# Re-assignment of the three general PSUM banks among the projections, the second-norm transposes and the gate/hidden products, with matching schedule steps and waits

A Trainium2 kernel in raw Bass, reviewed for correctness before it was run.

## The reference

~~~python
import numpy as np
import jax
import jax.numpy as jnp
def _softmax(x, axis=-1):
    return jax.nn.softmax(x, axis=axis)
def _gelu(x):
    return jax.nn.gelu(x, approximate=True)
def _silu(x):
    return jax.nn.silu(x)
def _sigmoid(x):
    return jax.nn.sigmoid(x)
def _layernorm(x, axis=-1, eps=1e-05):
    m = jnp.mean(x, axis=axis, keepdims=True)
    v = jnp.var(x, axis=axis, keepdims=True)
    return (x - m) / jnp.sqrt(v + eps)
def _scatter_add(tgt, idx, src, axis=0):
    return tgt.at[idx].add(src)
def _segment_sum(src, seg, n):
    return jax.ops.segment_sum(src, seg, n)
kernel_name = 'mk_cond_seq_d2_seqx_r4_830f2a'
def setup_inputs(seed: int=0):
    np.random.seed(seed)
    _w = jnp.asarray
    def _rec_inputs():
        import jax
        import jax.numpy as jnp
        _rk = jax.random.key(seed)
        x = 7.22e-05 + 1 * jax.random.normal(jax.random.fold_in(_rk, 1), (8, 512, 256), jnp.float32)
        _lenS = 512 - jax.random.randint(jax.random.fold_in(_rk, 7), (8,), 0, max(1, 512 // 4) + 1, jnp.int32)
        _lenS2 = 512 - jax.random.randint(jax.random.fold_in(_rk, 8), (8,), 0, max(1, 512 // 4) + 1, jnp.int32)
        cond_256 = -0.0209273 + 1.04763 * jax.random.normal(jax.random.fold_in(_rk, 11), (8, 64), jnp.float32)
        return (x, cond_256)
    x, cond_256 = _rec_inputs()
    def _L0_cond_setup():
        import jax, jax.numpy as jnp
        import numpy as np
        from math import sqrt
        D_MODEL = 256
        N_HEADS = 16
        D_T = 64
        D_HID = 4 * D_MODEL
        EPS = 1e-06
        def _rmsnorm(x):
            return x * jax.lax.rsqrt(jnp.mean(x * x, axis=-1, keepdims=True) + EPS)
        def _ada_rmsnorm(x, t, gamma_w, beta_w):
            gamma = (t @ gamma_w.T)[:, None, :]
            beta = (t @ beta_w.T)[:, None, :]
            return gamma * _rmsnorm(x) + beta
        def _attention(x, W_q, W_k, W_v, W_o):
            b, l, dm = x.shape
            d_head = dm // N_HEADS
            scale = sqrt(N_HEADS / dm)
            def split(y):
                return y.reshape(b, l, N_HEADS, d_head).transpose(0, 2, 1, 3)
            q = split(x @ W_q.T)
            k = split(x @ W_k.T)
            v = split(x @ W_v.T)
            attn = jax.nn.softmax(scale * jnp.einsum('bnqd,bnkd->bnqk', q, k), axis=-1)
            o = jnp.einsum('bnqk,bnkd->bnqd', attn, v)
            o = o.transpose(0, 2, 1, 3).reshape(b, l, dm)
            return o @ W_o.T
        def _swiglu(x, gate_w, hidden_w, out_w, out_b):
            return jax.nn.silu(x @ gate_w.T) * (x @ hidden_w.T) @ out_w.T + out_b
        key = jax.random.key(seed)
        ks = jax.random.split(key, 16)
        s = 0.02
        inp = {'x': jax.random.normal(ks[0], (4, 512, D_MODEL), dtype=jnp.float32), 't': jax.random.normal(ks[1], (4, D_T), dtype=jnp.float32), 'attn_gamma_w': jax.random.normal(ks[2], (D_MODEL, D_T), dtype=jnp.float32) * s, 'attn_beta_w': jax.random.normal(ks[3], (D_MODEL, D_T), dtype=jnp.float32) * s, 'W_q': jax.random.normal(ks[4], (D_MODEL, D_MODEL), dtype=jnp.float32) * s, 'W_k': jax.random.normal(ks[5], (D_MODEL, D_MODEL), dtype=jnp.float32) * s, 'W_v': jax.random.normal(ks[6], (D_MODEL, D_MODEL), dtype=jnp.float32) * s, 'W_o': jax.random.normal(ks[7], (D_MODEL, D_MODEL), dtype=jnp.float32) * s, 'attn_alpha_w': jax.random.normal(ks[8], (D_MODEL, D_T), dtype=jnp.float32) * s, 'ffn_gamma_w': jax.random.normal(ks[9], (D_MODEL, D_T), dtype=jnp.float32) * s, 'ffn_beta_w': jax.random.normal(ks[10], (D_MODEL, D_T), dtype=jnp.float32) * s, 'gate_w': jax.random.normal(ks[11], (D_HID, D_MODEL), dtype=jnp.float32) * s, 'hidden_w': jax.random.normal(ks[12], (D_HID, D_MODEL), dtype=jnp.float32) * s, 'out_w': jax.random.normal(ks[13], (D_MODEL, D_HID), dtype=jnp.float32) * s, 'out_b': jnp.zeros((D_MODEL,), dtype=jnp.float32), 'ffn_alpha_w': jax.random.normal(ks[14], (D_MODEL, D_T), dtype=jnp.float32) * s}
        return inp
    _L0_cond_all = _L0_cond_setup()
    _L0_cond_in = {k: v for k, v in _L0_cond_all.items() if k in ('attn_gamma_w', 'attn_beta_w', 'W_q', 'W_k', 'W_v', 'W_o', 'attn_alpha_w', 'ffn_gamma_w', 'ffn_beta_w', 'gate_w', 'hidden_w', 'out_w', 'out_b', 'ffn_alpha_w')}
    del _L0_cond_all
    def _L1_cond_setup():
        import jax, jax.numpy as jnp
        import numpy as np
        EPS = 1e-06
        def act_quant(x):
            scale = 127.0 / jnp.clip(jnp.max(jnp.abs(x), axis=-1, keepdims=True), 1e-05, None)
            return jnp.clip(jnp.round(x * scale), -128.0, 127.0) / scale
        def weight_quant(w):
            scale = 1.0 / jnp.clip(jnp.mean(jnp.abs(w)), 1e-05, None)
            return jnp.clip(jnp.round(w * scale), -1.0, 1.0) / scale
        key = jax.random.key(seed)
        k0, k1, k2, k3, k4 = jax.random.split(key, 5)
        B, S, D, FF, C = (4, 1024, 256, 1024, 64)
        return {'x': jax.random.normal(k0, (B, S, D), jnp.float32), 'cond': jax.random.normal(k1, (B, C), jnp.float32), 'norm_w': jax.random.normal(k2, (D, C), jnp.float32) * 0.02, 'up_w': jax.random.normal(k3, (2 * FF, D), jnp.float32) * 0.02, 'down_w': jax.random.normal(k4, (D, FF), jnp.float32) * 0.02}
    _L1_cond_all = _L1_cond_setup()
    _L1_cond_in = {k: v for k, v in _L1_cond_all.items() if k in ('norm_w', 'up_w', 'down_w')}
    del _L1_cond_all
    return {'x': x, 'cond_256': cond_256, 'L0_cond_attn_gamma_w': _L0_cond_in['attn_gamma_w'], 'L0_cond_attn_beta_w': _L0_cond_in['attn_beta_w'], 'L0_cond_W_q': _L0_cond_in['W_q'], 'L0_cond_W_k': _L0_cond_in['W_k'], 'L0_cond_W_v': _L0_cond_in['W_v'], 'L0_cond_W_o': _L0_cond_in['W_o'], 'L0_cond_attn_alpha_w': _L0_cond_in['attn_alpha_w'], 'L0_cond_ffn_gamma_w': _L0_cond_in['ffn_gamma_w'], 'L0_cond_ffn_beta_w': _L0_cond_in['ffn_beta_w'], 'L0_cond_gate_w': _L0_cond_in['gate_w'], 'L0_cond_hidden_w': _L0_cond_in['hidden_w'], 'L0_cond_out_w': _L0_cond_in['out_w'], 'L0_cond_out_b': _L0_cond_in['out_b'], 'L0_cond_ffn_alpha_w': _L0_cond_in['ffn_alpha_w'], 'L1_cond_norm_w': _L1_cond_in['norm_w'], 'L1_cond_up_w': _L1_cond_in['up_w'], 'L1_cond_down_w': _L1_cond_in['down_w']}
def reference(x, cond_256, L0_cond_attn_gamma_w, L0_cond_attn_beta_w, L0_cond_W_q, L0_cond_W_k, L0_cond_W_v, L0_cond_W_o, L0_cond_attn_alpha_w, L0_cond_ffn_gamma_w, L0_cond_ffn_beta_w, L0_cond_gate_w, L0_cond_hidden_w, L0_cond_out_w, L0_cond_out_b, L0_cond_ffn_alpha_w, L1_cond_norm_w, L1_cond_up_w, L1_cond_down_w):
    import jax
    import jax.numpy as jnp
    def _L0_cond_ref(x, t, attn_gamma_w, attn_beta_w, W_q, W_k, W_v, W_o, attn_alpha_w, ffn_gamma_w, ffn_beta_w, gate_w, hidden_w, out_w, out_b, ffn_alpha_w):
        import jax, jax.numpy as jnp
        import numpy as np
        from math import sqrt
        D_MODEL = 256
        N_HEADS = 16
        D_T = 64
        D_HID = 4 * D_MODEL
        EPS = 1e-06
        def _rmsnorm(x):
            return x * jax.lax.rsqrt(jnp.mean(x * x, axis=-1, keepdims=True) + EPS)
        def _ada_rmsnorm(x, t, gamma_w, beta_w):
            gamma = (t @ gamma_w.T)[:, None, :]
            beta = (t @ beta_w.T)[:, None, :]
            return gamma * _rmsnorm(x) + beta
        def _attention(x, W_q, W_k, W_v, W_o):
            b, l, dm = x.shape
            d_head = dm // N_HEADS
            scale = sqrt(N_HEADS / dm)
            def split(y):
                return y.reshape(b, l, N_HEADS, d_head).transpose(0, 2, 1, 3)
            q = split(x @ W_q.T)
            k = split(x @ W_k.T)
            v = split(x @ W_v.T)
            attn = jax.nn.softmax(scale * jnp.einsum('bnqd,bnkd->bnqk', q, k), axis=-1)
            o = jnp.einsum('bnqk,bnkd->bnqd', attn, v)
            o = o.transpose(0, 2, 1, 3).reshape(b, l, dm)
            return o @ W_o.T
        def _swiglu(x, gate_w, hidden_w, out_w, out_b):
            return jax.nn.silu(x @ gate_w.T) * (x @ hidden_w.T) @ out_w.T + out_b
        a_alpha = (t @ attn_alpha_w.T)[:, None, :]
        x = x + a_alpha * _attention(_ada_rmsnorm(x, t, attn_gamma_w, attn_beta_w), W_q, W_k, W_v, W_o)
        f_alpha = (t @ ffn_alpha_w.T)[:, None, :]
        return x + f_alpha * _swiglu(_ada_rmsnorm(x, t, ffn_gamma_w, ffn_beta_w), gate_w, hidden_w, out_w, out_b)
    def _L1_cond_ref(x, cond, norm_w, up_w, down_w):
        import jax, jax.numpy as jnp
        import numpy as np
        EPS = 1e-06
        def act_quant(x):
            scale = 127.0 / jnp.clip(jnp.max(jnp.abs(x), axis=-1, keepdims=True), 1e-05, None)
            return jnp.clip(jnp.round(x * scale), -128.0, 127.0) / scale
        def weight_quant(w):
            scale = 1.0 / jnp.clip(jnp.mean(jnp.abs(w)), 1e-05, None)
            return jnp.clip(jnp.round(w * scale), -1.0, 1.0) / scale
        scale = cond @ norm_w.T + 1.0
        ms = jnp.mean(x * x, axis=-1, keepdims=True)
        h = x * (scale[:, None, :] * jax.lax.rsqrt(ms + EPS))
        u = h @ up_w.T
        val, gate = jnp.split(u, 2, axis=-1)
        h = val * jax.nn.gelu(gate, approximate=False)
        hq = h + jax.lax.stop_gradient(act_quant(h) - h)
        wq = down_w + jax.lax.stop_gradient(weight_quant(down_w) - down_w)
        y = hq @ wq.T
        return y + x
    x = _L0_cond_ref(x, cond_256, L0_cond_attn_gamma_w, L0_cond_attn_beta_w, L0_cond_W_q, L0_cond_W_k, L0_cond_W_v, L0_cond_W_o, L0_cond_attn_alpha_w, L0_cond_ffn_gamma_w, L0_cond_ffn_beta_w, L0_cond_gate_w, L0_cond_hidden_w, L0_cond_out_w, L0_cond_out_b, L0_cond_ffn_alpha_w)
    x = _L1_cond_ref(x, cond_256, L1_cond_norm_w, L1_cond_up_w, L1_cond_down_w)
    return x
_drawn_inputs = setup_inputs
def setup_inputs(seed=0):
    import zlib
    import numpy as np
    out = dict(_drawn_inputs(seed))
    spreads = {'L0_cond_out_b': (0.0, 0.1)}
    factors = {}
    for name, (base, spread) in spreads.items():
        noise = np.random.default_rng([zlib.crc32(name.encode()), seed]).standard_normal(out[name].shape)
        drawn = base * np.exp(spread * noise) if base else spread * noise
        out[name] = jnp.asarray(drawn.astype(out[name].dtype))
    for name, factor in factors.items():
        out[name] = (out[name] * factor).astype(out[name].dtype)
    return out
~~~

## The kernel before

This version passed the check below.

Parts that the change does not touch are left out, as marked.

~~~python
from contextlib import ExitStack
import concourse.bass as bass
from concourse import mybir
F32 = mybir.dt.float32
F32R = mybir.dt.float32r
F16 = mybir.dt.float16
BF16 = mybir.dt.bfloat16
ALU = mybir.AluOpType
ACT = mybir.ActivationFunctionType
AX_X = mybir.AxisListType.X
P = 128
EPS = 1e-6
QUANT_EPS = 1e-5
ROUND = 12582912.0
def build(nc, x, cond, w, out):
    B, S, D = x.shape
    C = cond.shape[1]
    F = w["gate_w"].shape[0]
    H = 16
    DH = D // H
    SCALE = (H / D) ** 0.5
    KD = D // P
    KF = F // P
    TT = S // P
    HT = P // DH
    NPART = 3
    KROWS = 6 * DH
    VW = 2 * DH
    Q_PARTS = (0, 1, 2, 0, 1, 0)
    K_PARTS = (0, 0, 0, 1, 1, 2)
    NCH = 2 * KF
    HALF = S // 2
    STEPS = 2 * H
    T_SQ1, T_XN1, T_XT1, T_H1, T_HH1, T_HL1 = 1, 2, 3, 4, 5, 5
    T_QK, T_V = (7, 8, 10, 11), (12, 13)
    T_MAX = 18
    GROUP = 4
    T_TURN = [T_MAX + 2 * GROUP * (g + 1) for g in range(H // GROUP)]
    T_ST = T_MAX + 11
    T_PV = T_ST + 2
    T_OT = T_PV + STEPS + 2
    T_OP = (T_OT + 3, T_OT + 4)
    T_SQ2, T_XN2, T_XT2, T_H2, T_HH2, T_HL2 = [T_OT + n for n in (6, 7, 8, 9, 10, 10)]
    T_GH = [T_OT + 13 + n - (n > 5) for n in range(NCH)]
    T_DOWN = [t + 2 for t in T_GH]
    T_BIAS = T_OT + 17
    Z_TERN = (18, 19, 20, 21, 22, 24, 25)
    Z_UP = 29
    Z_TILES = 30
    Z_WHOLE = (3, 13)
    assert T_DOWN[-1] + 1 < 3 * STEPS
    KT = S // P
    NP_BUF = 6
    NG = H // GROUP
    KINDS = ("attn_gamma_w", "attn_beta_w", "ffn_gamma_w", "ffn_beta_w", "norm_w", "attn_alpha_w", "ffn_alpha_w")
    NSC = 5
    NFIRST = 2
    Z_REST, Z_WEIGHTS = 14, 15
    with ExitStack() as ctx:
        def sb(name, shape, dt=F32):
            return ctx.enter_context(nc.sbuf_tensor(name, shape, dt))
        def ps(name, shape, dt=F32):
            return ctx.enter_context(nc.psum_tensor(name, shape, dt))
        def sem(name):
            return ctx.enter_context(nc.semaphore(name))
        parts_d = nc.dram_tensor("parts_d", (B, 2, NPART, D, S), BF16).ap()
        v_d = nc.dram_tensor("v_d", (B, P, TT, H, VW), F32).ap()
        shift_d = nc.dram_tensor("shift_d", (B, NPART, H * TT, P), BF16).ap()
        alpha_d = nc.dram_tensor("alpha_d", (B, 3 * D), F32).ap()
        x2_d = nc.dram_tensor("x2_d", (B, S, D), F32).ap()
# ... lines 71 to 74 left out
        wdown = sb("wdown", [P, KF, D], BF16)
        ident = sb("ident", [P, P], F32)
        ident_bf = sb("ident_bf", [P, P], BF16)
        ones = sb("ones", [P, P], F32)
# ... lines 79 to 142 left out
        x1_b = vst_all[:, TT * D:2 * TT * D].rearrange("p (t d) -> p t d", d=D)
        h32_b = qk3[:, :, :, :].rearrange("p a n t -> p (a n t)")[:, 0:2 * KD * S].bitcast(F32).rearrange("p (k t) -> p k t", k=KD)
        qi = [v3_flat.bitcast(BF16)[:, F * n:F * (n + 1)] for n in range(2)]
        qT = [v3_flat.bitcast(BF16)[:, F * (2 + n):F * (3 + n)] for n in range(2)]
        qs = sb("qs", [P, TT, 4])
        stage_q = qst[:, :, :].rearrange("p h t -> p (h t)").bitcast(F32)
        raw_qkv = stage_q[:, 0:3 * KD * D].rearrange("p (n i) -> p n i", i=D)
        raw_gh = p32_flat[:, 0:2 * KF * D].rearrange("p (n i) -> p n i", i=D)
        raw_out = p32_flat[:, 2 * KF * D:2 * KF * D + KD * F].rearrange("p (n i) -> p n i", i=F)
        core = ps("core", [P, 4, 512])
        smb = [core[:, n, :] for n in range(2)]
        stb = [core[:, 2 + n, :] for n in range(2)]
        core_flat = core[:, :, :].rearrange("p a b -> p (a b)")
        pvb = ps("pvb", [P, 512])
        gen = [ps(f"gen{i}", [P, 512]) for i in range(3)]
        xt_bank = gen[1][:, 0:KD * P]
        down_bank = gen[1][:, D:2 * D]
        qt_bank = pvb[:, :].bitcast(BF16)
        XT_BANK, QK_BANK, V_BANK, OT_BANK, OP_BANK = (2, 0), (0, 1, 1, 2), (0, 2), (0, 1), (1, 2)
        Y_BANK = 2
        wbank = gen + [pvb]
        up_bank = smb + stb
        tern_bank = [smb[n].bitcast(BF16) for n in range(2)]
        def two_banks(b, pair):
            return (0, 2) if b == B - 1 else pair
        def gh_bank(b, n):
            return gen[0] if b == B - 1 else gen[n % 2]
        qkv_bank = [smb[1], stb[0], stb[1]]
        names = """past raw_ffn_load raw_up_load raw_down_load raw_qkv_load raw_o_load cond_load cond2_load ob_load ident_set consts_set cond_t cond_tc cw_t cw_tc cw2_t cw2_tc
        tab_mm tab_copy tab2_mm tab2_copy stack_first qkv_t qkv_hi qkv_lo row_mm row_copy row_ob alpha_stored kones
        wt_t wt_hi wt_lo cur_set cur2_set
        xa_load xr_load al_load sq1 ms1 rs1 xn1 xt1 h32_1 hh1 hl1
        qk_mm qk_h qk_r qk_m qk_l v_mm v_h parts0_st parts1_st v_st stack0_ld stack1_ld v0_ld v1_ld
        smax_mm smax shift_t shift_c shift_st shift_ld
        st_mm exp_ pv_mm o_raw o_tr o_rec o_norm
        o_t oh ol oproj xt_ x1_ x1b sq2 ms2 rs2 xn2 xt2 h32_2 hh2 hl2
        gh_mm tanh_ u_ a_ ah a_lo y_mm yt x2_ x2_st
        wsum wsum_mm wq_ tern tern_t_ tern_c up_t up_hi up_lo
        x2_ld0 x2_ld1 x2_ld2 x2_ld3 xr_ld0 xr_ld1 xr_ld2 xr_ld3 out_st0 out_st1 out_st2 out_st3
        sq3 ms3 rs3 xn3 xt3 h32_3 hh3 hl3 g_mm v2_mm gelu hmul amax qscale q32_ qi_ q_t q_tc d_mm final
        """.split()
        s = {n: sem(n) for n in names}
        def need(eng, name, per, b, k):
            v = b * per + k
            if isinstance(v, int) and (v <= 0 or b >= B):
                return
            eng.wait_ge(s[name], v)
        def ring(b, m):
            return (b * STEPS + m) % NP_BUF
        def past(eng, b):
            if not isinstance(b, int):
# ... lines 194 to 197 left out
        def timeline(i, prev, here, prep):
            there = (prep, here, prev)
            def at(z, t):
                return [i + 1 - t // STEPS] if t % STEPS == z and there[t // STEPS] else []
            def stream(z, t0):
                third = next(n for n in range(3) if t0 <= z + n * STEPS < t0 + STEPS)
# ... lines 204 to 206 left out
        L_Q, L_QT, L_DOWN = 0, 1, 2
        FIRST_TILE = L_SQ3
        HALVES = [1] * (STEPS - Z_TILES) + [2 if Z_WHOLE[0] <= z < Z_WHOLE[1] else 1 for z in range(STEPS)]
# ... lines 210 to 232 left out
        WG_QKV = groups(cols(raw_qkv), 3 * KD, KD, wqkv)
        WG = (groups(cols(raw_o), KD, KD, wo)
# ... lines 235 to 237 left out
        WG_UP = groups(lambda r, k: raw_up[r // KF][:, r % KF, k * P:(k + 1) * P], 2 * KF, KD, wup)
# ... lines 239 to 242 left out
        def _(sp):
            def need_sp(name, per, b, k):
                need(sp, name, per, b, k)
                past(sp, b)
# ... lines 247 to 383 left out
        def _(pool):
            pool.memset(ident[:, :], 0.0).then_inc(s["ident_set"], 1)
            pool.memset(ident_bf[:, :], 0.0).then_inc(s["ident_set"], 1)
            pool.wait_ge(s["ident_set"], 2)
# ... lines 388 to 394 left out
            def rstd(b, i):
                need(pool, f"sq{i}", TT, b, TT)
                past(pool, b)
                st = stat[:, i % 2]
                pool.tensor_scalar(st[:, 1, :], st[:, 0, :], 1.0 / D, EPS, ALU.mult, ALU.add).then_inc(s[f"ms{i}"], 1)
                need(pool, f"ms{i}", 1, b, 1)
                pool.tensor_tensor(st[:, 2, :], st[:, 1, :], half_pow[:, :], ALU.pow).then_inc(s[f"rs{i}"], 1)
            def h_lo(b, i, h):
                for k in range(KD):
                    need(pool, f"hh{i}", KD, b, k + 1)
                    pool.tensor_tensor(h[1][:, k, :], h32[:, k, :], h[0][:, k, :].bitcast(F32), ALU.subtract).then_inc(s[f"hl{i}"], 1)
            def qk_parts(b, j):
                need(pool, "qk_m", 2 * KD, b, j + 1)
# ... lines 408 to 445 left out
            def rstd_b(b, t):
                need(pool, "sq3", TT, b, t + 1)
                past(pool, b)
                pool.tensor_scalar(stat[:, 1, 1, t:t + 1], stat[:, 1, 0, t:t + 1], 1.0 / D, EPS, ALU.mult, ALU.add).then_inc(s["ms3"], 1)
                need(pool, "ms3", TT, b, t + 1)
                pool.tensor_tensor(stat[:, 1, 2, t:t + 1], stat[:, 1, 1, t:t + 1], half_pow[:, 0:1], ALU.pow).then_inc(s["rs3"], 1)
# ... lines 452 to 455 left out
            def integers(b, t):
# ... lines 457 to 460 left out
                past(pool, b)
                pool.tensor_scalar(qi[t % 2], q32[t % 2], -ROUND, 1.0, ALU.add, ALU.mult).then_inc(s["qi_"], 1)
            def first_half(at):
                for b, t in at(L_SQ3):
# ... lines 465 to 473 left out
        def _(act):
            def split_hi(gs, t_sem, hi_sem, banks, g0=0, g1=None):
                for g in range(g0, len(gs) if g1 is None else g1):
                    act.wait_ge(s[t_sem], g + 1)
# ... lines 478 to 480 left out
            def squares(b, i, src):
                for t in range(TT):
                    act.activation(xn[:, t, :], src[:, t, :], ACT.Square, accum_out=stat[:, i % 2, 0, t:t + 1]).then_inc(s[f"sq{i}"], 1)
            def h_hi(b, i, h):
                for k in range(KD):
                    need(act, f"h32_{i}", KD, b, k + 1)
                    act.copy(h[0][:, k, :], h32[:, k, :]).then_inc(s[f"hh{i}"], 1)
            def exp(b, m):
                for k in range(2):
                    need(act, "st_mm", 2 * STEPS, b, 2 * m + k + 1)
                    if k == 0:
                        need(act, "pv_mm", NG * KT, b, (m - NP_BUF) // 2 + 1)
                    act.activation(p32[:, ring(b, m), k * S:(k + 1) * S], stb[k], ACT.Exp, scale=SCALE).then_inc(s["exp_"], 1)
            def o_out(b, g):
                need(act, "pv_mm", NG * KT, b, KT * (g + 1))
                need(act, "o_tr", NG, b, g)
                act.copy(oraw[:, :], pvb[:, :]).then_inc(s["o_raw"], 1)
            def tanh(b, n):
# ... lines 499 to 501 left out
                need(act, "u_", NCH, b, n - 1)
                act.activation(th[:, n % 2, :], gh_bank(b, n)[:, 0:HALF], ACT.Tanh, scale=0.5).then_inc(s["tanh_"], 1)
            def a_high(b, n):
                need(act, "a_", NCH, b, n + 1)
                need(act, "y_mm", NCH, b, n - 1)
                act.copy(a2[0][:, n % 2, :], a32[:, n % 2, :]).then_inc(s["ah"], 1)
            def qk_high(b, j):
                need(act, "qk_mm", 2 * KD, b, j + 1)
                need(act, f"parts{j % 2}_st", 16 * KD, b, 16 * (j // 2))
                act.copy(qk3[:, j % 2, 0, :], gen[QK_BANK[j]][:, :]).then_inc(s["qk_h"], 1)
            def v_high(b, j):
                need(act, "v_mm", TT // 2, b, j + 1)
                need(act, "v_st", 16, b, 0)
                act.copy(v3[:, 2 * j:2 * j + 2, :, 0:DH], gen[V_BANK[j]][:, :].rearrange("p (t h d) -> p t h d", t=2, h=H)).then_inc(s["v_h"], 1)
            def qk_middle(b, j):
                need(act, "qk_r", 2 * KD, b, j + 1)
                act.copy(qk3[:, j % 2, 1, :], rest[j]).then_inc(s["qk_m"], 1)
            def o_high(b):
                need(act, "gh_mm", NCH, b, 0)
                for k in range(KD):
                    need(act, "o_t", KD, b, k + 1)
                    act.copy(hs[0][:, k, :], gen[two_banks(b, OT_BANK)[k]][:, :]).then_inc(s["oh"], 1)
            def iteration(i, *there):
                at, stream = timeline(i, *there)
# ... lines 526 to 607 left out
        def _(dve):
            dve.wait_ge(s["cond_t"], 1)
            dve.tensor_copy(condT[:, :], gen[0][0:C, 0:B]).then_inc(s["cond_tc"], 1)
            dve.wait_ge(s["cw_t"], 1)
            dve.tensor_copy(a32_flat[0:C, 0:NFIRST * D], core_flat[0:C, 0:NFIRST * D]).then_inc(s["cw_tc"], 1)
            dve.wait_ge(s["tab_mm"], 1)
            nt, nf = NSC * KD, NFIRST * KD
            dve.tensor_copy(table[:, 0:nf, :].rearrange("p n b -> p (n b)"), gen[1][:, 0:nf * B]).then_inc(s["tab_copy"], 1)
            def other_tables():
                dve.wait_ge(s["cw2_t"], 1)
                dve.tensor_copy(x1_flat[0:C, 0:(NSC - NFIRST) * D], core_flat[0:C, 0:(NSC - NFIRST) * D]).then_inc(s["cw2_tc"], 1)
                dve.tensor_copy(cwT_rows, core_flat[0:C, (NSC - NFIRST) * D:(NSC - NFIRST + 2) * D]).then_inc(s["cw2_tc"], 1)
                dve.wait_ge(s["tab2_mm"], 1)
                dve.tensor_copy(table[:, nf:nt - KD, :].rearrange("p n b -> p (n b)"), gen[1][:, 0:(nt - KD - nf) * B]).then_inc(s["tab2_copy"], 1)
                dve.tensor_scalar(table[:, nt - KD:nt, :].rearrange("p n b -> p (n b)"), gen[1][:, (nt - KD - nf) * B:(nt - nf) * B], 1.0, None, ALU.add).then_inc(s["tab2_copy"], 1)
                dve.wait_ge(s["row_mm"], 1)
                dve.tensor_copy(arow[:, 0:2 * D], pvb[0:B, :]).then_inc(s["row_copy"], 1)
                dve.wait_ge(s["row_copy"], 1)
                dve.wait_ge(s["ob_load"], 16)
                dve.tensor_tensor(arow[:, 2 * D:3 * D], arow[:, D:2 * D], obrow[:, :], ALU.mult).then_inc(s["row_ob"], 1)
            def split_lo(gs, hi_sem, lo_sem, banks, g0=0, g1=None):
                for g in range(g0, len(gs) if g1 is None else g1):
                    dst = gs[g][1]
                    dve.wait_ge(s[hi_sem], g + 1)
                    dve.tensor_tensor(dst[1], banks[g % len(banks)][:, :], dst[0].bitcast(F32), ALU.subtract).then_inc(s[lo_sem], 1)
            def xnorm(b, i, src):
                need(dve, f"rs{i}", 1, b, 1)
                for t in range(TT):
                    dve.tensor_scalar(xn[:, t, :], src[:, t, :], stat[:, i % 2, 2, t:t + 1], None, ALU.mult).then_inc(s[f"xn{i}"], 1)
            def affine(b, i, gamma, beta, c):
                for k in range(KD):
                    need(dve, f"xt{i}", KD, b, k + 1)
                    scale = cur[:, c, gamma * KD + k:gamma * KD + k + 1]
                    if beta is None:
                        dve.tensor_scalar(h32[:, k, :], gen[XT_BANK[k]][:, :], scale, None, ALU.mult).then_inc(s[f"h32_{i}"], 1)
                    else:
                        dve.tensor_scalar(h32[:, k, :], gen[XT_BANK[k]][:, :], scale, cur[:, c, beta * KD + k:beta * KD + k + 1],
                                          ALU.mult, ALU.add).then_inc(s[f"h32_{i}"], 1)
            def tiles(t):
                return t.rearrange("p (t d) -> p t d", t=2)
            def scaled(name, to, src, col):
                dve.tensor_tensor(tiles(to), tiles(src[:, :]),
                                  al[:, col:col + D].unsqueeze(1).broadcast_to([P, 2, D]), ALU.mult).then_inc(s[name], 1)
            def maxima(b, n):
                need(dve, "smax_mm", 2 * STEPS, b, n + 1)
                dve.tensor_reduce(negmax[:, n // TT, n % TT:n % TT + 1], smb[n % 2], AX_X, ALU.max, negate=True).then_inc(s["smax"], 1)
            def shift_parts(b, g):
                turned = smb[0][0:GROUP * TT, 0:P]
                need(dve, "shift_t", NG, b, g + 1)
                need(dve, "shift_st", 16 * NG, b, 16 * g)
                dve.tensor_copy(shift3[:, 0, :], turned).then_inc(s["shift_c"], 1)
                need(dve, "shift_c", 4 * NG, b, 4 * g + 1)
                dve.tensor_tensor(shift32[:, :], turned, shift3[:, 0, :], ALU.subtract).then_inc(s["shift_c"], 1)
                need(dve, "shift_c", 4 * NG, b, 4 * g + 2)
                dve.tensor_copy(shift3[:, 1, :], shift32[:, :]).then_inc(s["shift_c"], 1)
                need(dve, "shift_c", 4 * NG, b, 4 * g + 3)
                dve.tensor_tensor(shift3[:, 2, :], shift32[:, :], shift3[:, 1, :], ALU.subtract).then_inc(s["shift_c"], 1)
            def heads_out(b, g):
# ... lines 666 to 672 left out
                dve.tensor_tensor(o[:, :, g * GROUP * DH:(g + 1) * GROUP * DH].rearrange("p q (h d) -> p q h d", d=DH), pv[:, :, :, 0:DH],
                                  orec[:, :, :].unsqueeze(3).broadcast_to([P, TT, GROUP, DH]), ALU.mult).then_inc(s["o_norm"], 1)
            def qk_rest(b, j):
                need(dve, "qk_h", 2 * KD, b, j + 1)
                dve.tensor_tensor(rest[j], gen[QK_BANK[j]][:, :], qk3[:, j % 2, 0, :], ALU.subtract).then_inc(s["qk_r"], 1)
            def o_low(b):
                for k in range(KD):
                    need(dve, "oh", KD, b, k + 1)
                    dve.tensor_tensor(hs[1][:, k, :], gen[two_banks(b, OT_BANK)[k]][:, :], hs[0][:, k, :].bitcast(F32), ALU.subtract).then_inc(s["ol"], 1)
            def first_residual(b, c):
                if c == 0:
# ... lines 684 to 691 left out
            def swiglu(b, n):
                need(dve, "tanh_", NCH, b, n + 1)
                dve.scalar_tensor_tensor(out=ug[:, n % 2, :], in0=th[:, n % 2, :], scalar=1.0,
                                         in1=gh_bank(b, n)[:, 0:HALF], op0=ALU.add, op1=ALU.mult).then_inc(s["u_"], 1)
                need(dve, "u_", NCH, b, n + 1)
                need(dve, "a_lo", NCH, b, n - 1)
                dve.scalar_tensor_tensor(out=a32[:, n % 2, :], in0=ug[:, n % 2, :], scalar=0.5,
                                         in1=gh_bank(b, n)[:, HALF:2 * HALF], op0=ALU.mult, op1=ALU.mult).then_inc(s["a_"], 1)
            def second_residual(b, c):
                if c == 0:
# ... lines 702 to 704 left out
                need(dve, "yt", 2, b, c + 1)
                dve.tensor_tensor(x1[:, 2 * c:2 * c + 2, :], tiles(h32[:, c, :]), x1[:, 2 * c:2 * c + 2, :], ALU.add).then_inc(s["x2_"], 1)
            def ternary_weights(step):
                if step == 0:
                    dve.wait_ge(s["raw_down_load"], 16)
                    dve.tensor_reduce(wabs[:, :], raw_down, AX_X, ALU.add, apply_absolute_value=True).then_inc(s["wsum"], 1)
                if step == 2:
                    dve.wait_ge(s["wsum_mm"], 1)
                    dve.tensor_scalar(wmean[:, :], smb[1][:, 0:1], 1.0 / (D * F), QUANT_EPS, ALU.mult, ALU.max).then_inc(s["wq_"], 1)
                    dve.wait_ge(s["wq_"], 1)
                    dve.reciprocal(winv[:, :], wmean[:, :]).then_inc(s["wq_"], 1)
                    dve.wait_ge(s["wq_"], 2)
                    dve.tensor_scalar(raw_down, raw_down, winv[:, 0:1], 1.0, ALU.mult, ALU.min).then_inc(s["wq_"], 1)
                if step == 3:
                    dve.wait_ge(s["wq_"], 3)
                    dve.tensor_scalar(raw_down, raw_down, -1.0, ROUND, ALU.max, ALU.add).then_inc(s["wq_"], 1)
                if step == 4:
                    dve.wait_ge(s["wq_"], 4)
                    dve.wait_ge(s["xt2"], KD * (B - 1))
                    dve.wait_ge(s["qk_l"], 2 * KD * B)
                    dve.tensor_scalar(tern, raw_down, ROUND, None, ALU.subtract).then_inc(s["tern"], 1)
                if step >= 5:
                    n = step - 5
# ... lines 728 to 733 left out
            def iteration(i, *there):
                at, stream = timeline(i, *there)
                for z in range(STEPS):
# ... lines 737 to 753 left out
                    for b in at(z, T_XN1):
                        if i == -1:
                            dve.wait_ge(s["tab_copy"], 1)
                            dve.tensor_copy(cur[:, 0, 0:nf].unsqueeze(2), table[:, 0:nf, bass.ds(b, 1)]).then_inc(s["cur_set"], 1)
                        else:
                            dve.tensor_copy(cur[:, 0, :].unsqueeze(2), table[:, :, bass.ds(b, 1)]).then_inc(s["cur_set"], 1)
                        xnorm(b, 1, xa)
                        if i == -1:
# ... lines 762 to 768 left out
                    for b in at(z, T_XN2):
                        dve.tensor_copy(cur[:, 1, :].unsqueeze(2), table[:, :, bass.ds(b, 1)]).then_inc(s["cur2_set"], 1)
                        xnorm(b, 2, x1)
                    for b in at(z, T_H2):
# ... lines 773 to 796 left out
            def norm_b(b, t):
                if t == 0:
                    need(dve, "h32_3", KD * TT, b, 0)
                    dve.tensor_copy(cur[:, 0, :].unsqueeze(2), table[:, :, bass.ds(b, 1)]).then_inc(s["cur_set"], 1)
                need(dve, "rs3", TT, b, t + 1)
                dve.tensor_scalar(xn_b[:, t, :], xa[:, t, :], stat[:, 1, 2, t:t + 1], None, ALU.mult).then_inc(s["xn3"], 1)
            def scale_b(b, t):
                if b == 0 and t == 0:
# ... lines 805 to 809 left out
                for k in range(KD):
                    dve.tensor_scalar(h32_b[:, k, t * P:(t + 1) * P], xt_bank[:, k * P:(k + 1) * P], cur[:, 0, 4 * KD + k:4 * KD + k + 1],
                                      None, ALU.mult).then_inc(s["h32_3"], 1)
            def h_mul(b, t, c):
                need(dve, "gelu", 2 * TT, b, 2 * t + c + 1)
                need(dve, "v2_mm", 2 * TT, b, 2 * t + c + 1)
                dve.tensor_tensor(hb[t % 2][:, c * S:(c + 1) * S], stb[c], ge[:, c, :], ALU.mult).then_inc(s["hmul"], 1)
            def quantise(b, t):
                need(dve, "hmul", 2 * TT, b, 2 * t + 2)
                q = [qs[:, t, n:n + 1] for n in range(4)]
                dve.tensor_reduce(q[0], hb[t % 2], AX_X, ALU.max, apply_absolute_value=True).then_inc(s["amax"], 1)
                need(dve, "amax", TT, b, t + 1)
                dve.tensor_scalar(q[1], q[0], QUANT_EPS, 1.0 / 127.0, ALU.max, ALU.mult).then_inc(s["qscale"], 1)
                need(dve, "qscale", 3 * TT, b, 3 * t + 1)
                dve.reciprocal(q[2], q[1]).then_inc(s["qscale"], 1)
                dve.tensor_scalar(q[3], q[1], wmean[:, 0:1], None, ALU.mult).then_inc(s["qscale"], 1)
                need(dve, "qscale", 3 * TT, b, 3 * t + 3)
                need(dve, "qi_", TT, b, t - 1)
                dve.tensor_scalar(q32[t % 2], hb[t % 2], q[2], ROUND, ALU.mult, ALU.add).then_inc(s["q32_"], 1)
            def q_copy(b, t):
                need(dve, "q_t", TT, b, t + 1)
                need(dve, "d_mm", TT, b, t - 1)
                dve.tensor_scalar(qT[t % 2], qt_bank, 127.0, -128.0, ALU.min, ALU.max).then_inc(s["q_tc"], 1)
            def finish(b, t):
# ... lines 834 to 836 left out
                dve.scalar_tensor_tensor(out=x1_b[:, t, :], in0=down_bank, scalar=qs[:, t, 3:4],
                                         in1=xr_b[:, t, :], op0=ALU.mult, op1=ALU.add).then_inc(s["final"], 1)
            def first_half(at):
                for b, t in at(L_XN3):
# ... lines 841 to 857 left out
        def _(pe):
# ... lines 859 to 864 left out
            pe.wait_ge(s["cond_load"], 16 * (1 + NFIRST))
            pe.transpose(gen[0][0:C, 0:B], condr[:, :], ident[0:B, 0:B]).then_inc(s["cond_t"], 1)
            for i in range(NFIRST):
                for k in range(KD):
# ... lines 869 to 876 left out
            last.then_inc(s["tab_mm"], 1)
            def transpose_weights(gs, t_sem, lo_sem, banks, g0=0, g1=None):
                for g in range(g0, len(gs) if g1 is None else g1):
                    if g >= len(banks):
                        pe.wait_ge(s[lo_sem], g + 1 - len(banks))
                    for i, a in enumerate(gs[g][0]):
                        last = pe.transpose(banks[g % len(banks)][:, i * P:(i + 1) * P], a, ident[:, :])
                    last.then_inc(s[t_sem], 1)
            def other_tables():
                pe.wait_ge(s["cond2_load"], 16 * (len(KINDS) - NFIRST))
                pe.wait_ge(s["qkv_lo"], len(WG_QKV))
                for i in range(len(KINDS) - NFIRST):
                    for k in range(KD):
                        last = pe.transpose(core_flat[0:C, (i * KD + k) * P:(i * KD + k + 1) * P], cw[:, NFIRST + i, k, :], ident[:, :])
                last.then_inc(s["cw2_t"], 1)
                pe.wait_ge(s["cw2_tc"], 2)
                pe.wait_ge(s["qk_r"], 2 * KD)
                for i in range(NSC - NFIRST):
                    for k in range(KD):
                        n = i * KD + k
                        last = pe.matmul(gen[1][:, n * B:(n + 1) * B], cwT_rest[:, i, k * P:(k + 1) * P], condT[:, :], start=True, stop=True)
                last.then_inc(s["tab2_mm"], 1)
                pe.matmul(pvb[0:B, :], condT[:, :], cwT_rows, start=True, stop=True).then_inc(s["row_mm"], 1)
            def other_weights(g):
                if g == 0:
                    pe.wait_ge(s["raw_o_load"], 16)
                    pe.wait_ge(s["v_h"], TT // 2)
                    pe.wait_ge(s["tab2_copy"], 2)
                    pe.wait_ge(s["row_copy"], 1)
                if g == 1:
                    pe.wait_ge(s["raw_ffn_load"], 16 * 3)
                transpose_weights(WG, "wt_t", "wt_lo", wbank, g, g + 1)
            def norm_t(b, i):
                need(pe, f"xn{i}", TT, b, TT)
                for k in range(KD):
                    for t in range(TT):
                        last = pe.transpose(gen[XT_BANK[k]][:, t * P:(t + 1) * P], xn[:, t, k * P:(k + 1) * P], ident[:, :])
                    last.then_inc(s[f"xt{i}"], 1)
            def col(pair, k, a, n):
                return [t[:, k, a:a + n] for t in pair]
            def scores_max(b, n):
                if n % (TT * HT) == 0 and (b, n) != (0, 0):
                    tile = n // (TT * HT)
                    need(pe, f"stack{tile}_ld", 192, b, 192)
                if (b, n) == (0, 0):
                    pe.wait_ge(s["stack_first"], 192)
                    pe.wait_ge(s["cw2_tc"], 2)
                if (b, n) == (0, TT * GROUP):
                    pe.wait_ge(s["stack0_ld"], 192)
                need(pe, "smax", 2 * STEPS, b, n - 1)
                h, q = n // TT, n % TT
                pe.matmul(smb[n % 2], qst[0:KROWS, h, q * P:(q + 1) * P], kst[0:KROWS, h, :], start=True, stop=True).then_inc(s["smax_mm"], 1)
            def shift_turn(b, g):
                need(pe, "smax", 2 * STEPS, b, TT * GROUP * (g + 1))
                pe.transpose(smb[0][0:GROUP * TT, 0:P], negmax[:, g * GROUP:(g + 1) * GROUP, :].rearrange("p h t -> p (h t)"), ident[:, :]).then_inc(s["shift_t"], 1)
            def scores(b, m):
                g, kt, pair = m // (2 * KT), m % (2 * KT) // 2, m % 2
# ... lines 934 to 943 left out
                    need(pe, f"v{g // 2}_ld", 16, b, 16)
                if kt == 0:
                    need(pe, "o_norm", NG, b, g)
                need(pe, "exp_", 2 * STEPS, b, 2 * m + 2)
                for j in range(GROUP):
                    last = pe.matmul(pvb[j * VW:(j + 1) * VW, :], vst[:, kt, GROUP * g + j, :],
                                     p32[:, ring(b, m - 1 + j // 2), (j % 2) * S:(j % 2 + 1) * S], start=(kt == 0), stop=(kt == KT - 1))
                last.then_inc(s["pv_mm"], 1)
            def turn_group(b, g):
                need(pe, "o_raw", NG, b, g + 1)
                for q in range(TT):
                    last = pe.transpose(pvb[:, q * P:(q + 1) * P], oraw[:, q * P:(q + 1) * P], ident[:, :])
                last.then_inc(s["o_tr"], 1)
            def project_qk(b, j):
                if j == 0:
                    need(pe, "hl1", KD, b, KD)
                    if b == 0:
                        pe.wait_ge(s["qkv_lo"], len(WG_QKV))
                for name, per, other, k in ((), (("xt_", 2, b - 2, 1),), (("qk_r", 2 * KD, b, 2),), (("h32_2", KD, b - 2, 1), ("xt_", 2, b - 2, 2)))[j]:
                    need(pe, name, per, other, k)
                col0 = ((j % 2) * KD + j // 2) * P
                exact(gen[QK_BANK[j]][:, :], [(col(wqkv, k, col0, P), col(hp, k, 0, S)) for k in range(KD)]).then_inc(s["qk_mm"], 1)
            def project_v(b, j):
                if j == 0:
                    need(pe, "h32_2", KD, b - 2, 2)
                need(pe, "qk_r", 2 * KD, b, (1, 2 * KD)[j])
                for t in range(2):
                    last = exact(gen[V_BANK[j]][:, t * D:(t + 1) * D],
                                 [(col(hp, k, (2 * j + t) * P, P), col(wqkv, k, 2 * D, D)) for k in range(KD)])
                last.then_inc(s["v_mm"], 1)
            def turn_o(b):
                need(pe, "o_norm", NG, b, NG)
                need(pe, "a_", NCH, b, 0)
                need(pe, "v_h", TT // 2, b + 1, TT // 2)
                for k in range(KD):
                    for t in range(TT):
                        last = pe.transpose(gen[two_banks(b, OT_BANK)[k]][:, t * P:(t + 1) * P], o[:, t, k * P:(k + 1) * P], ident[:, :])
                    last.then_inc(s["o_t"], 1)
            def project_o(b, c):
                if c == 0:
                    need(pe, "ol", KD, b, KD)
                if c == 1:
                    need(pe, "yt", 2, b, 0)
                    need(pe, "h32_1", KD, b + 2, 1)
                for t in range(2):
                    last = exact(gen[two_banks(b, OP_BANK)[c]][:, t * D:(t + 1) * D],
                                 [(col(oT, k, (2 * c + t) * P, P), col(wo, k, 0, D)) for k in range(KD)])
                last.then_inc(s["oproj"], 1)
            def gate_hidden(b, n):
                c, j = n // KF, n % KF
                if n == 0:
                    need(pe, "hl2", KD, b, KD)
                    need(pe, "v_h", TT // 2, b + 2, 1)
                need(pe, "a_", NCH, b, n if b == B - 1 else n - 1)
                for k2 in range(2):
                    last = exact(gh_bank(b, n)[:, k2 * HALF:(k2 + 1) * HALF],
                                 [(col(wgh, k, k2 * F + j * P, P), col(hs, k, c * HALF, HALF)) for k in range(KD)])
                last.then_inc(s["gh_mm"], 1)
            def swiglu_down(b, n):
                c, j = n // KF, n % KF
                if n == 0:
                    need(pe, "v_h", TT // 2, b + 2, 2)
                if n == KF:
                    need(pe, "yt", 2, b, 1)
                need(pe, "ah", NCH, b, n + 1)
                need(pe, "a_lo", NCH, b, n + 1)
                for t in range(2):
                    last = exact(gen[Y_BANK][:, t * D:(t + 1) * D],
                                 [([p[:, n % 2, t * P:(t + 1) * P] for p in a2], [p[:, j, :] for p in wout])],
                                 start=(j == 0 and t == 0), stop=(j == KF - 1), skip_group_check=True)
                last.then_inc(s["y_mm"], 1)
# ... lines 1015 to 1040 left out
            def iteration(i, *there):
                at, stream = timeline(i, *there)
                for z in range(STEPS):
# ... lines 1044 to 1060 left out
                            scores_max(b2, 2 * m)
                    for b, m in stream(z, T_MAX):
                        scores_max(b, 2 * m + 1)
                    for b in at(z, T_OT):
                        turn_o(b)
                    if i == -1 and z == T_XN1:
                        pe.wait_ge(s["raw_qkv_load"], 16 * 3)
                        transpose_weights(WG_QKV, "qkv_t", "qkv_lo", qkv_bank)
                    if i == 0 and z == 0:
                        pe.wait_ge(s["wt_lo"], len(WG))
                    for b in at(z, T_XT1):
                        need(pe, "v_h", TT // 2, b, 0)
                        need(pe, "yt", 2, b - 3, 2)
                        need(pe, "ol", KD, b - 2, 1)
                        norm_t(b, 1)
                    for c in range(2):
                        for b in at(z, T_OP[c]):
                            project_o(b, c)
                    for j, t in enumerate(T_QK):
                        for b in at(z, t):
                            project_qk(b, j)
                    for b in at(z, T_XT2):
                        need(pe, "qk_r", 2 * KD, b + 2, 1)
                        norm_t(b, 2)
                    for j, t in enumerate(T_V):
                        for b in at(z, t):
                            project_v(b, j)
                    if i == -1 and z == Z_REST:
                        other_tables()
                    if i == -1 and 0 <= z - Z_WEIGHTS < len(WG):
                        other_weights(z - Z_WEIGHTS)
                    for n, t in enumerate(T_GH):
                        for b in at(z, t):
                            gate_hidden(b, n)
                    for n, t in enumerate(T_DOWN):
                        for b in at(z, t):
                            swiglu_down(b, n)
                    for b, m in stream(z, T_PV + 1):
                        if m % (2 * KT) == 2 * KT - 1:
                            turn_group(b, m // (2 * KT))
                    if i == B - 1 and z in Z_TERN:
                        ternary_weights(Z_TERN.index(z))
# ... lines 1103 to 1106 left out
            def norm_t_b(b, t):
# ... lines 1108 to 1110 left out
                for k in range(KD):
                    last = pe.transpose(xt_bank[:, k * P:(k + 1) * P], xn_b[:, t, k * P:(k + 1) * P], ident[:, :])
                last.then_inc(s["xt3"], 1)
            def unit(b, t, c):
# ... lines 1115 to 1153 left out
_INS = ["x", "cond_256"] + ["L0_cond_" + n for n in _L0] + ["L1_cond_" + n for n in _L1]
def kernel(**inputs):
# ... lines 1156 to 1160 left out
    for name in _INS:
        a = _np.ascontiguousarray(inputs[name])
        arrays[f"in_{name}_dram"] = a
        aps[name] = nc.dram_tensor(f"in_{name}_dram", a.shape, mybir.dt.from_np(a.dtype), kind="ExternalInput").ap()
    out = nc.dram_tensor("out_dram", arrays["in_x_dram"].shape, F32, kind="ExternalOutput").ap()
# ... lines 1166 to 1170 left out
~~~

## The change

The change spreads the tensor engine's work for two overlapping batches more evenly over `gen[0]`, `gen[1]` and `gen[2]`. The four Q/K projections now rotate through banks 0, 1, 2, 0 and V goes to banks 1 and 2. The second normalisation's transposes use banks 0 and 1, except in the last batch. The steps `T_QK`, `T_V` and `T_XT2` onward move by one to fit, and the PE waits are rewritten for each bank's new previous user.

~~~diff
--- before.py
+++ after.py
@@ -31,17 +31,17 @@
     NCH = 2 * KF
     HALF = S // 2
     STEPS = 2 * H
     T_SQ1, T_XN1, T_XT1, T_H1, T_HH1, T_HL1 = 1, 2, 3, 4, 5, 5
-    T_QK, T_V = (7, 8, 10, 11), (12, 13)
+    T_QK, T_V = (7, 8, 10, 12), (13, 14)
     T_MAX = 18
     GROUP = 4
     T_TURN = [T_MAX + 2 * GROUP * (g + 1) for g in range(H // GROUP)]
     T_ST = T_MAX + 11
     T_PV = T_ST + 2
     T_OT = T_PV + STEPS + 2
     T_OP = (T_OT + 3, T_OT + 4)
-    T_SQ2, T_XN2, T_XT2, T_H2, T_HH2, T_HL2 = [T_OT + n for n in (6, 7, 8, 9, 10, 10)]
+    T_SQ2, T_XN2, T_XT2, T_H2, T_HH2, T_HL2 = [T_OT + n for n in (6, 7, 9, 10, 11, 11)]
     T_GH = [T_OT + 13 + n - (n > 5) for n in range(NCH)]
     T_DOWN = [t + 2 for t in T_GH]
     T_BIAS = T_OT + 17
     Z_TERN = (18, 19, 20, 21, 22, 24, 25)
@@ -157,15 +157,17 @@
         gen = [ps(f"gen{i}", [P, 512]) for i in range(3)]
         xt_bank = gen[1][:, 0:KD * P]
         down_bank = gen[1][:, D:2 * D]
         qt_bank = pvb[:, :].bitcast(BF16)
-        XT_BANK, QK_BANK, V_BANK, OT_BANK, OP_BANK = (2, 0), (0, 1, 1, 2), (0, 2), (0, 1), (1, 2)
+        XT_BANK, XT2_BANK, QK_BANK, V_BANK, OT_BANK, OP_BANK = (2, 0), (0, 1), (0, 1, 2, 0), (1, 2), (0, 1), (1, 2)
         Y_BANK = 2
         wbank = gen + [pvb]
         up_bank = smb + stb
         tern_bank = [smb[n].bitcast(BF16) for n in range(2)]
         def two_banks(b, pair):
             return (0, 2) if b == B - 1 else pair
+        def turned_bank(b, i):
+            return XT_BANK if i == 1 or b == B - 1 else XT2_BANK
         def gh_bank(b, n):
             return gen[0] if b == B - 1 else gen[n % 2]
         qkv_bank = [smb[1], stb[0], stb[1]]
         names = """past raw_ffn_load raw_up_load raw_down_load raw_qkv_load raw_o_load cond_load cond2_load ob_load ident_set consts_set cond_t cond_tc cw_t cw_tc cw2_t cw2_tc
@@ -638,11 +640,11 @@
                 for k in range(KD):
                     need(dve, f"xt{i}", KD, b, k + 1)
                     scale = cur[:, c, gamma * KD + k:gamma * KD + k + 1]
                     if beta is None:
-                        dve.tensor_scalar(h32[:, k, :], gen[XT_BANK[k]][:, :], scale, None, ALU.mult).then_inc(s[f"h32_{i}"], 1)
+                        dve.tensor_scalar(h32[:, k, :], gen[turned_bank(b, i)[k]][:, :], scale, None, ALU.mult).then_inc(s[f"h32_{i}"], 1)
                     else:
-                        dve.tensor_scalar(h32[:, k, :], gen[XT_BANK[k]][:, :], scale, cur[:, c, beta * KD + k:beta * KD + k + 1],
+                        dve.tensor_scalar(h32[:, k, :], gen[turned_bank(b, i)[k]][:, :], scale, cur[:, c, beta * KD + k:beta * KD + k + 1],
                                           ALU.mult, ALU.add).then_inc(s[f"h32_{i}"], 1)
             def tiles(t):
                 return t.rearrange("p (t d) -> p t d", t=2)
             def scaled(name, to, src, col):
@@ -909,9 +911,9 @@
             def norm_t(b, i):
                 need(pe, f"xn{i}", TT, b, TT)
                 for k in range(KD):
                     for t in range(TT):
-                        last = pe.transpose(gen[XT_BANK[k]][:, t * P:(t + 1) * P], xn[:, t, k * P:(k + 1) * P], ident[:, :])
+                        last = pe.transpose(gen[turned_bank(b, i)[k]][:, t * P:(t + 1) * P], xn[:, t, k * P:(k + 1) * P], ident[:, :])
                     last.then_inc(s[f"xt{i}"], 1)
             def col(pair, k, a, n):
                 return [t[:, k, a:a + n] for t in pair]
             def scores_max(b, n):
@@ -958,16 +960,16 @@
                 if j == 0:
                     need(pe, "hl1", KD, b, KD)
                     if b == 0:
                         pe.wait_ge(s["qkv_lo"], len(WG_QKV))
-                for name, per, other, k in ((), (("xt_", 2, b - 2, 1),), (("qk_r", 2 * KD, b, 2),), (("h32_2", KD, b - 2, 1), ("xt_", 2, b - 2, 2)))[j]:
+                for name, per, other, k in ((), (("xt_", 2, b - 2, 1),), (("xt_", 2, b - 2, 2),), (("h32_2", KD, b - 2, 1), ("qk_r", 2 * KD, b, 1)))[j]:
                     need(pe, name, per, other, k)
                 col0 = ((j % 2) * KD + j // 2) * P
                 exact(gen[QK_BANK[j]][:, :], [(col(wqkv, k, col0, P), col(hp, k, 0, S)) for k in range(KD)]).then_inc(s["qk_mm"], 1)
             def project_v(b, j):
                 if j == 0:
                     need(pe, "h32_2", KD, b - 2, 2)
-                need(pe, "qk_r", 2 * KD, b, (1, 2 * KD)[j])
+                need(pe, "qk_r", 2 * KD, b, (2, 3)[j])
                 for t in range(2):
                     last = exact(gen[V_BANK[j]][:, t * D:(t + 1) * D],
                                  [(col(hp, k, (2 * j + t) * P, P), col(wqkv, k, 2 * D, D)) for k in range(KD)])
                 last.then_inc(s["v_mm"], 1)
@@ -992,8 +994,10 @@
             def gate_hidden(b, n):
                 c, j = n // KF, n % KF
                 if n == 0:
                     need(pe, "hl2", KD, b, KD)
+                    need(pe, "qk_r", 2 * KD, b + 2, 2 * KD)
+                if n == 1:
                     need(pe, "v_h", TT // 2, b + 2, 1)
                 need(pe, "a_", NCH, b, n if b == B - 1 else n - 1)
                 for k2 in range(2):
                     last = exact(gh_bank(b, n)[:, k2 * HALF:(k2 + 1) * HALF],
@@ -1075,14 +1079,14 @@
                         norm_t(b, 1)
                     for c in range(2):
                         for b in at(z, T_OP[c]):
                             project_o(b, c)
+                    for b in at(z, T_XT2):
+                        need(pe, "qk_r", 2 * KD, b + 2, 2)
+                        norm_t(b, 2)
                     for j, t in enumerate(T_QK):
                         for b in at(z, t):
                             project_qk(b, j)
-                    for b in at(z, T_XT2):
-                        need(pe, "qk_r", 2 * KD, b + 2, 1)
-                        norm_t(b, 2)
                     for j, t in enumerate(T_V):
                         for b in at(z, t):
                             project_v(b, j)
                     if i == -1 and z == Z_REST:
~~~

## The check

The check is the build for the chip, then a run in the instruction-level simulator with its race detector on. The run must end, and the outputs must be finite and agree with the reference within bounds. The ways it can end:

A. it passes
B. a data race: two accesses to the same memory (SBUF, PSUM or DRAM) that nothing orders, a PSUM bank conflict among them
C. a semaphore race: a wait that different increments can meet, or an increment or clear that is not ordered with a wait and can change what the wait sees
D. deadlock or hang: instructions wait on each other for ever, whether the build finds the cycle, the simulator stops, or the run times out
E. NaN or inf turns up in an output or on the way
F. wrong values: finite, but they differ from the reference by more than the check allows
G. a read of memory that was never written or still holds another tile's data, or an access out of bounds
H. the build refuses the kernel: no space, an operand or instruction that the hardware rules do not allow, or a check of the builder such as low-precision accumulation
I. the chip stops the program with an error

## The review, before the run

Sizes: B=8, KD=2, KF=8, TT=4, STEPS=32, NCH=16. In iteration i the prep batch is p=i+1 and the previous batch is b=p-2.

**Steady state, in PE order**
- z=1: `turn_o(b)` writes banks 0 and 1. It waits for `a_` of b-1 and `v_h(b+1, 2)`. The new QK3 use of bank 0 by b+1 is drained by `gate_hidden(b-1, 0)`, which waits `qk_r` to 2*KD. For b=0 no such call ran. There `o_norm` covers it, because it comes from a much later DVE instruction than `qk_rest(1, 3)`.
- z=3: XT1(p) writes banks 2 and 0. QK2 and V1 of p-1 in bank 2 are covered, because V1 waits `qk_r` 3 and XT1 waits `v_h`. Bank 0 is covered by `ol(b, 1)`.
- z=4, 5: `project_o` writes banks 1 and 2, with unchanged waits.
- z=7, 8: QK0 in bank 0 follows `hl1`. QK1 in bank 1 follows `xt_` 1.
- z=10: XT2(b) writes banks 0 and 1 and waits `qk_r(p, 2)`, which covers QK0 and QK1. QK2 in bank 2 follows `xt_` 2.
- z=12: QK3 in bank 0 follows `h32_2` 1 and `qk_r` 1.
- z=13, 14: V0 in bank 1 follows `h32_2` 2 and `qk_r` 2. V1 in bank 2 follows `qk_r` 3.
- z=14, 15, 16: gate 0 follows `qk_r` 4, gate 1 follows `v_h` 1, and the down product follows `v_h` 2.

All of these are closed.

**Tail**
- For b=B-2 there is no prep batch, so `need` drops the `qk_r` wait. XT2 still waits `xn2`, which depends on `x1` and so on `xt_` of both halves.
- For b=B-1, `turned_bank` returns the old pair. Writer and reader both call `turned_bank(b, i)`, so they agree.
- `T_DOWN[-1]`=94, so the assertion holds.

**Prologue, i=-1.** This is the least trusted place, because setup work shares the same banks.
- `other_weights(0)` writes bank 0, now last used by QK3(0). PE has already passed `pe.wait_ge(s["qk_r"], 2 * KD)` in `other_tables`, so this is safe.
- `other_tables` runs at z=`Z_REST`=14, after both V projections in PE order. It writes `gen[1][:, n * B:(n + 1) * B]` in six matmuls, columns 0 to 47.
- Its waits are `cond2_load`, `qkv_lo`, `cw2_tc` 2 and `qk_r` 4. In the old layout bank 1's last users were QK1 and QK2, and `qk_r` 4 drained them.
- Bank 1's last user is now V0(0), written at z=13 because `V_BANK` is (1, 2). Its reader is ScalarE: `act.copy(v3[:, 2 * j:2 * j + 2, :, 0:DH], gen[V_BANK[j]]...)`, which increments `v_h`.
- None of the four waits implies `v_h` ≥ 1. `qk_r` 4 depends on `qk_h` 4, the copy of the step-12 projection, and V0 is projected at step 13. `cw2_tc` comes from DVE copies that wait only for `cw2_t` from PE. The wait on `v_h` (`TT // 2`) first appears in `other_weights(0)` at z=15, after the table matmuls.
- PE's write of bank 1 and ScalarE's read of V0(0) are therefore unordered on the same partitions and columns.
- The Trainium skill's PSUM page says a matmul write and a ScalarE read of one bank and quadrant must be kept apart by a semaphore. The copy probably finishes first in time, because PE still has V1 and ten transposes to run, so the values may be right. A race detector would still report it.

**Other kinds of fault**
- Deadlock: the new waits point to earlier steps. The hidden DVE and ACT order could matter for QK3 at step 12 against `other_tables` at 14, but two steps remain.
- Semaphores: no increments changed. All counts stay cumulative, with one producer each.
- Build: shapes and dtypes are unchanged. `b == B - 1` is already used by `two_banks`.
- Numerics: the arithmetic is unchanged.

Chances: A 14%, B 76%, C 1%, D 5%, E 0.5%, F 2%, G 0.5%, H 0.5%, I 0.5%.

Forecast: B

## The result

The version failed with a data race.

~~~text
PsumBankConflict: PSUM bank conflict (core 0): PE WRITE(gen1) and the earlier Activation READ(gen1) both use PSUM bank 6, partitions 0-31, and nothing orders them: the earlier instruction is Activation instruction #20 and engine PE is only synchronized with Activation instructions through #19. Two engines may not access one 2048-byte PSUM bank within the same 32-partition quadrant at the same time, reads included and whether or not their bytes overlap (here partitions 0-127 on Activation and 0-127 on PE): the bank is one single-ported RAM per partition and the hardware does not arbitrate. On trn2 the NEFF runs to completion and NRT reports TRAINIUM_NC_ERROR_TYPE_PSUM_COLLISION (NRT_EXEC_COMPLETED_WITH_ERR, code 1004), a colliding read can return corrupted data and a colliding Activation or DVE write is mostly dropped; measured for every pairing of a PE write, an Activation read or write and a DVE read or write in one block, clean across quadrants and across banks. Order the two with a semaphore wait, or put them on different banks. (neuron-cc's scheduler fences such pairs, in a pass concourse does not run; Tile serializes the accesses to each PSUM bank.)
Prior Instruction I-1826 : ACT TensorCopy wait:S[v_mm]>=1 out=[dt.float32@v3_set:[[2048, 128], [32, 32], [1, 16]]] in=[dt.float32@gen1_set:[[512, 128], [1, 512]]]  update:S[v_h]++1
Current Instruction I-8432 :  PE Matmult wait:S[qk_r]>=4 out=[dt.float32@gen1_set:[[512, 128], [1, 8]]] in=[dt.float32@condT_set:[[8, 64], [1, 8]], dt.float32@x1_set:[[1024, 64], [1, 128]]] start_tensor_calc=True stop_tensor_calc=True tile_size=(64, 128) tile_position=(0, 0) 
~~~

## The repair

A later version passed the same check. Against the failing version:

~~~diff
--- before.py
+++ after.py
@@ -886,19 +886,19 @@
                     last.then_inc(s[t_sem], 1)
             def other_tables():
                 pe.wait_ge(s["cond2_load"], 16 * (len(KINDS) - NFIRST))
                 pe.wait_ge(s["qkv_lo"], len(WG_QKV))
                 for i in range(len(KINDS) - NFIRST):
                     for k in range(KD):
                         last = pe.transpose(core_flat[0:C, (i * KD + k) * P:(i * KD + k + 1) * P], cw[:, NFIRST + i, k, :], ident[:, :])
                 last.then_inc(s["cw2_t"], 1)
                 pe.wait_ge(s["cw2_tc"], 2)
-                pe.wait_ge(s["qk_r"], 2 * KD)
+                pe.wait_ge(s["v_h"], 1)
                 for i in range(NSC - NFIRST):
                     for k in range(KD):
                         n = i * KD + k
                         last = pe.matmul(gen[1][:, n * B:(n + 1) * B], cwT_rest[:, i, k * P:(k + 1) * P], condT[:, :], start=True, stop=True)
                 last.then_inc(s["tab2_mm"], 1)
                 pe.matmul(pvb[0:B, :], condT[:, :], cwT_rows, start=True, stop=True).then_inc(s["row_mm"], 1)
             def other_weights(g):
                 if g == 0:
                     pe.wait_ge(s["raw_o_load"], 16)
~~~

## Why

The fault is in the setup code of the prologue, iteration i = -1. There `other_tables` writes bank `gen[1]` by a fixed name, and its last wait still names the bank's former user.

**Before the change.** `QK_BANK` was (0, 1, 1, 2) and `V_BANK` was (0, 2). The last projections in `gen[1]` were therefore Q/K projections 1 and 2. `qk_rest` increments `qk_r` only after waiting for `qk_h`, so `pe.wait_ge(s["qk_r"], 2 * KD)`, a wait for 4, covered both ScalarE's and VectorE's reads of the bank.

**After the change.** `QK_BANK` is (0, 1, 2, 0) and `V_BANK` is (1, 2). For batch 0, PE runs in this order:
1. Step 12 runs Q/K projection 3 into `gen[0]`.
2. Step 13 (`T_V[0]`) runs V projection 0 into `gen[1]`.
3. Step 14 runs V projection 1 into `gen[2]`.
4. Step 14 (`Z_REST`), later in the code, runs `other_tables`, which writes `gen[1][:, n * B:(n + 1) * B]` in six matmuls, columns 0 to 47.

V projection 0 is read by ScalarE in `v_high`, which increments `v_h`. The waits in front of the table matmuls are `cond2_load`, `qkv_lo`, `cw2_tc` and `qk_r` ≥ 4, and none of them depends on that copy. The first `v_h` wait printed that PE meets is in `other_weights(0)`, at step 15.

**The tool's message.** The prior instruction waits for `v_mm` ≥ 1 and increments `v_h`. That wait is b * 2 + j + 1, so it equals 1 only for `v_high(0, 0)`. The current instruction is a PE matmul that waits for `qk_r` ≥ 4 and writes 8 columns of `gen1` from `condT`, which is the table matmul of `other_tables`. `gen1` is bank 6, after four banks of `core`, one of `pvb` and one of `gen0`. PE is synchronised with Activation through #19, and the V copy is #20, one past what PE's waits cover. The bytes overlap as well: table matmuls that ran early would overwrite columns 0 to 47 before ScalarE read them.

**The repair.** One wait is replaced by `pe.wait_ge(s["v_h"], 1)`. The semaphore is raised by the copy itself, so PE cannot write the bank until the read is complete. This is a cure and does not merely silence the check. Bank 1's earlier user, Q/K projection 1, stays covered because V projection 0 already waited for `qk_r` ≥ 2 in `project_v`.

Removing the `qk_r` wait is not part of the cure. Keeping it and adding the `v_h` wait should also work; not run. The rest of the bank change is untouched by the repair and passed the check with it: `turned_bank`, the moved steps and the new waits in `project_qk`, `project_v` and `gate_hidden`.

**Not settled.** With `qk_r` ≥ 4 gone, `other_weights(0)`, which writes `gen[0]`, needs another order behind the reads of Q/K projection 3. Its waits for `v_h` 2 and `tab2_copy` 2 probably give that through the program order of ScalarE and VectorE, but those loops are left out above. The passing run shows only that the order exists. No run shows whether the two accesses would overlap in time in the failing version.

## On a chip

It could do harm if the copy and the matmul overlapped. The Trainium skill's PSUM page reports that a TensorE write and a ScalarE read in one bank and quadrant raise `PSUM_COLLISION` and that colliding reads mostly return wrong data, and by the code a matmul ahead of the copy would overwrite part of V. Whether the overlap would occur is timing that no run shows; the chip was not run.

## The review in hindsight

The review was right in both letter and place. The deciding step was to leave the steady-state rotation and treat the prologue as a separate user of the same banks. It listed the four waits of `other_tables`, noted "Bank 1's last user is now V0(0), written at z=13 because `V_BANK` is (1, 2)", and asked whether any of the four implied `v_h` ≥ 1. It then found the first `v_h` wait one step too late, in `other_weights(0)`. The tool's pair, the `v_h` copy against the matmul that waits for `qk_r` ≥ 4, is exactly that pair.

Its steady-state and tail conclusions agree with the later run, which passed with all those lines unchanged. Its guess that the copy "probably finishes first in time" stays untested. Its argument that `other_weights(0)` was safe leaned on the `qk_r` wait that the repair later removed. It held for the version under review but does not carry over to the repaired one.

## What to carry to other kernels

When a change moves work between PSUM banks, list every writer of each bank, including setup code that names a bank directly instead of through the changed tables. For each writer, find the bank's new last accesses on every other engine and check that the waits cover each of them, through a semaphore raised by that access on completion or by an instruction ordered after its completion. A wait that was enough for the former user can still be met while the new user's read is in flight. Different columns are no excuse: the skill's PSUM page asks for order by bank and quadrant.
